# Per-batch padded layout of the transposed queries in the fused cross-attention and ternary FFN kernel: allocation, padding memset, PSUM evacuation and score matmul

A Trainium2 kernel in raw Bass, reviewed for correctness before it was run.

## The reference

~~~python
import numpy as np
import jax
import jax.numpy as jnp
def _softmax(x, axis=-1):
    return jax.nn.softmax(x, axis=axis)
def _gelu(x):
    return jax.nn.gelu(x, approximate=True)
def _silu(x):
    return jax.nn.silu(x)
def _sigmoid(x):
    return jax.nn.sigmoid(x)
def _layernorm(x, axis=-1, eps=1e-05):
    m = jnp.mean(x, axis=axis, keepdims=True)
    v = jnp.var(x, axis=axis, keepdims=True)
    return (x - m) / jnp.sqrt(v + eps)
def _scatter_add(tgt, idx, src, axis=0):
    return tgt.at[idx].add(src)
def _segment_sum(src, seg, n):
    return jax.ops.segment_sum(src, seg, n)
kernel_name = 'mk_xattn_ffn_d1_seqx_r8_2c07eb'
def setup_inputs(seed: int=0):
    np.random.seed(seed)
    _w = jnp.asarray
    def _rec_inputs():
        import jax
        import jax.numpy as jnp
        _rk = jax.random.key(seed)
        x = 7.22e-05 + 1 * jax.random.normal(jax.random.fold_in(_rk, 1), (16, 56, 256), jnp.float32)
        _lenS = 56 - jax.random.randint(jax.random.fold_in(_rk, 7), (16,), 0, max(1, 56 // 4) + 1, jnp.int32)
        _lenS2 = 1500 - jax.random.randint(jax.random.fold_in(_rk, 8), (16,), 0, max(1, 1500 // 4) + 1, jnp.int32)
        _ctx_512P = jax.random.normal(jax.random.fold_in(_rk, 11), (16, 16, 64), jnp.float32)
        _ctx_512c = jax.random.dirichlet(jax.random.fold_in(_rk, 511), 0.3 * jnp.ones((16,), jnp.float32), (16, 1500))
        _ctx_512t = jnp.einsum('bsk,bkd->bsd', _ctx_512c, _ctx_512P)
        _ctx_512t = _ctx_512t * jax.lax.rsqrt(jnp.mean(jnp.square(_ctx_512t)) + 1e-12) * 0.953939
        ctx_512 = -0.000514642 + 1.00011 * (_ctx_512t + 0.3 * jax.random.normal(jax.random.fold_in(_rk, 611), (16, 1500, 64), jnp.float32))
        return (x, ctx_512)
    x, ctx_512 = _rec_inputs()
    def _L0_xattn_setup():
        import jax, jax.numpy as jnp
        import numpy as np
        B, S, H, NH, L = (2, 256, 256, 16, 64)
        HD = H // NH
        key = jax.random.key(seed)
        k1, k2, k3, k4, k5 = jax.random.split(key, 5)
        scale = 0.02
        return {'q': jax.random.normal(k1, (B, S, H), dtype=jnp.float32), 'latent_kv': jax.random.normal(k2, (B, S, L), dtype=jnp.float32), 'Wq': jax.random.normal(k3, (H, H), dtype=jnp.float32) * scale, 'Wkv_expand': jax.random.normal(k4, (2 * H, L), dtype=jnp.float32) * scale, 'Wout': jax.random.normal(k5, (H, H), dtype=jnp.float32) * scale}
    _L0_xattn_all = _L0_xattn_setup()
    _L0_xattn_in = {k: v for k, v in _L0_xattn_all.items() if k in ('Wq', 'Wkv_expand', 'Wout')}
    del _L0_xattn_all
    def _L0_ffn_setup():
        import jax, jax.numpy as jnp
        import numpy as np
        EPS = 1e-05
        def _quant_weight(w):
            scale = jnp.mean(jnp.abs(w)) + EPS
            wq = jnp.clip(jnp.round(w / scale), -1.0, 1.0)
            return (wq, scale)
        def _quant_act(x):
            s = jnp.max(jnp.abs(x), axis=-1, keepdims=True) / 127.0 + EPS
            xq = jnp.clip(jnp.round(x / s), -128.0, 127.0)
            return (xq, s)
        def _qlinear(x, w):
            wq, ws = _quant_weight(w)
            xq, xs = _quant_act(x)
            y = jnp.einsum('bsi,oi->bso', xq, wq)
            return y * xs * ws
        key = jax.random.key(seed)
        k1, k2, k3, k4 = jax.random.split(key, 4)
        H, I = (256, 1024)
        x = jax.random.normal(k1, (4, 512, H), dtype=jnp.float32)
        w_gate = jax.random.normal(k2, (I, H), dtype=jnp.float32) * (1.0 / np.sqrt(H))
        w_up = jax.random.normal(k3, (I, H), dtype=jnp.float32) * (1.0 / np.sqrt(H))
        w_down = jax.random.normal(k4, (H, I), dtype=jnp.float32) * (1.0 / np.sqrt(I))
        return {'x': x, 'w_gate': w_gate, 'w_up': w_up, 'w_down': w_down}
    _L0_ffn_all = _L0_ffn_setup()
    _L0_ffn_in = {k: v for k, v in _L0_ffn_all.items() if k in ('w_gate', 'w_up', 'w_down')}
    del _L0_ffn_all
    return {'x': x, 'ctx_512': ctx_512, 'L0_xattn_Wq': _L0_xattn_in['Wq'], 'L0_xattn_Wkv_expand': _L0_xattn_in['Wkv_expand'], 'L0_xattn_Wout': _L0_xattn_in['Wout'], 'L0_ffn_w_gate': _L0_ffn_in['w_gate'], 'L0_ffn_w_up': _L0_ffn_in['w_up'], 'L0_ffn_w_down': _L0_ffn_in['w_down']}
def reference(x, ctx_512, L0_xattn_Wq, L0_xattn_Wkv_expand, L0_xattn_Wout, L0_ffn_w_gate, L0_ffn_w_up, L0_ffn_w_down):
    import jax
    import jax.numpy as jnp
    def _L0_xattn_ref(q, latent_kv, Wq, Wkv_expand, Wout):
        import jax, jax.numpy as jnp
        import numpy as np
        B, S, H, NH, L = (2, 256, 256, 16, 64)
        HD = H // NH
        b, sq, _ = q.shape
        sk = latent_kv.shape[1]
        qp = q @ Wq.T
        kv = latent_kv @ Wkv_expand.T
        k, v = jnp.split(kv, 2, axis=-1)
        qh = qp.reshape(b, sq, NH, HD).transpose(0, 2, 1, 3)
        kh = k.reshape(b, sk, NH, HD).transpose(0, 2, 1, 3)
        vh = v.reshape(b, sk, NH, HD).transpose(0, 2, 1, 3)
        inv_sqrt_d = 1.0 / jnp.sqrt(jnp.float32(HD))
        scores = jnp.einsum('bhqd,bhkd->bhqk', qh, kh) * inv_sqrt_d
        causal = jnp.tril(jnp.ones((sq, sk), dtype=bool))
        scores = jnp.where(causal, scores, jnp.finfo(scores.dtype).min)
        attn = jax.nn.softmax(scores, axis=-1)
        out = jnp.einsum('bhqk,bhkd->bhqd', attn, vh)
        out = out.transpose(0, 2, 1, 3).reshape(b, sq, H)
        return out @ Wout.T
    def _L0_ffn_ref(x, w_gate, w_up, w_down):
        import jax, jax.numpy as jnp
        import numpy as np
        EPS = 1e-05
        def _quant_weight(w):
            scale = jnp.mean(jnp.abs(w)) + EPS
            wq = jnp.clip(jnp.round(w / scale), -1.0, 1.0)
            return (wq, scale)
        def _quant_act(x):
            s = jnp.max(jnp.abs(x), axis=-1, keepdims=True) / 127.0 + EPS
            xq = jnp.clip(jnp.round(x / s), -128.0, 127.0)
            return (xq, s)
        def _qlinear(x, w):
            wq, ws = _quant_weight(w)
            xq, xs = _quant_act(x)
            y = jnp.einsum('bsi,oi->bso', xq, wq)
            return y * xs * ws
        gate = jax.nn.silu(_qlinear(x, w_gate))
        up = _qlinear(x, w_up)
        return _qlinear(gate * up, w_down)
    x = x + _L0_xattn_ref(_layernorm(x, axis=-1), ctx_512, L0_xattn_Wq, L0_xattn_Wkv_expand, L0_xattn_Wout)
    x = x + _L0_ffn_ref(_layernorm(x, axis=-1), L0_ffn_w_gate, L0_ffn_w_up, L0_ffn_w_down)
    return x
_drawn_inputs = setup_inputs
def setup_inputs(seed=0):
    import zlib
    import numpy as np
    out = dict(_drawn_inputs(seed))
    spreads = {}
    factors = {'L0_xattn_Wq': 62.609}
    for name, (base, spread) in spreads.items():
        noise = np.random.default_rng([zlib.crc32(name.encode()), seed]).standard_normal(out[name].shape)
        drawn = base * np.exp(spread * noise) if base else spread * noise
        out[name] = jnp.asarray(drawn.astype(out[name].dtype))
    for name, factor in factors.items():
        out[name] = (out[name] * factor).astype(out[name].dtype)
    return out
~~~

## The kernel before

This version read memory that it had not written, or went out of bounds:

~~~text
RuntimeError: Attempt to read data for sbuf tensor qT (id: 20) accessed memory that's partially uninitialized
~~~

~~~python
from contextlib import ExitStack
import concourse.bass as bass
from concourse import mybir
F32, BF16 = mybir.dt.float32, mybir.dt.bfloat16
ALU = mybir.AluOpType
ACT = mybir.ActivationFunctionType
AX_X = mybir.AxisListType.X
P = 128
EPS = 1e-5
NEG = -3.0e38
MAGIC = 1.5 * 2.0 ** 23
def xattn_ffn(nc, x, ctx_512, wq, wkv, wout, w_gate, w_up, w_down, out):
    B, S, C = x.shape
    L = ctx_512.shape[2]
    I = w_gate.shape[0]
    HD = 16
    NH = C // HD
    T = B * S
    NT = T // P
    HALVES = C // P
    HH = NH // HALVES
    NP = B // 2
    NU = NP * HALVES
    Q = 64
    HP = HH // 2
    CT = 2 * 2 * S
    KT = 4 * 2 * S
    NQC, NKC = T // CT, T // KT
    VB = 4
    NV = B // VB
    NC8 = I // P
    GC = 512
    NG = I // GC
    WN = I * C
    WF = WN // P
    PIECE = 512
    NPIECE = WF // PIECE
    SCALE = float(HD) ** -0.5
    assert T % P == 0 and S <= Q and HALVES == 2 and NG == 2 and KT <= 512 and NT == 7
    LAG_T, LAG_V = 3, 4
    OP0 = 8
    XT0 = OP0 + 2
    GU0 = 18
    HT0 = GU0 + 2
    SLOTS = HT0 + NT
    ABS0 = 3
    TERN0 = ABS0 + 3
    misc = {s: [] for s in range(-1, SLOTS)}
    misc[-1] = [("wkvT", 0), ("ctxT", 0), ("ctxT", 1), ("k", 0, 0), ("k", 0, 1), ("wqT", 0),
                ("xT", 0), ("xT", 1), ("q", 0)]
    misc[0] += [("k", 1, 0), ("k", 1, 1)]
    misc[1] += [("xT", 2), ("xT", 3)]
    misc[2] += [("q", 1)]
    misc[3] += [("v", 0), ("xT", 4), ("xT", 5)]
    misc[4] += [("woT", 0)]
    misc[5] += [("q", 2), ("xT", 6)]
    misc[6] += [("v", 1)]
    misc[7] += [("q", 3)]
    misc[9] += [("v", 2)]
    misc[13] += [("v", 3)]
    for w in range(3):
        misc[ABS0 + w + 1] += [("mean", w)]
        for k in range(2):
            misc[TERN0 + 4 + 2 * w + k] += [("wT", w, k)]
    for u in range(NU):
        misc[u + LAG_V] += [("pv", u)]
    for t in range(NT):
        misc[XT0 + 2 * t] += [("xqT", t)]
    misc_no = {}
    for s in range(-1, SLOTS):
        for job in misc[s]:
            misc_no[job] = len(misc_no)
    with ExitStack() as ctx:
        def sb(name, shape, dt=F32):
            return ctx.enter_context(nc.sbuf_tensor(name, shape, dt))
        def sem(name):
            return ctx.enter_context(nc.semaphore(name))
        x_sb = sb("x_sb", [P, NT, C])
        ctx_sb = sb("ctx_sb", [2 * S, NP, L])
        wq_sb = sb("wq_sb", [P, HALVES, C])
        wkv_sb = sb("wkv_sb", [P, 4, L])
        wo_sb = sb("wo_sb", [P, HALVES, C])
        wf_sb = sb("wf_sb", [P, 3, WF])
        xn_sb = sb("xn_sb", [P, 4, C])
        xnT = sb("xnT", [P, HALVES, T])
        wqT = sb("wqT", [P, HALVES, C])
        woT = sb("woT", [P, HALVES, C])
        wkvT = sb("wkvT", [L, 2 * C])
        ctxT = sb("ctxT", [L, T + Q - S])
        kT = sb("kT", [P, NKC, HALVES, KT])
        k_wide = sb("k_wide", [P, HALVES, HH, T])
        qT = sb("qT", [P, HALVES, T + Q - S])
        v_wide = sb("v_wide", [P, B, NH // 2, 2 * HD])
        soft = sb("soft", [P, 3, HH, S])
        p_norm = sb("p_norm", [P, 3, HH, Q])
        pT = sb("pT", [P, 2, HP, P])
        attnT = sb("attnT", [P, HALVES, T])
        mx = sb("mx", [P, 3, HH])
        den = sb("den", [P, 3, HH])
        rden = sb("rden", [P, 3, HH])
        ident = sb("ident", [P, P])
        ident_b = sb("ident_b", [P, P], BF16)
        sel2 = sb("sel2", [P, P], BF16)
        causal = sb("causal", [P, S], BF16)
        head_mask = sb("head_mask", [P, HH])
        minus_half = sb("minus_half", [P, 1])
        mean_w = sb("mean_w", [P, P])
        stats = sb("stats", [P, 2 * NT, 6])
        mv = sb("mv", [P, 2 * NT, 2])
        veps = sb("veps", [P, 2 * NT])
        rstd = sb("rstd", [P, 2 * NT])
        y_sb = sb("y_sb", [P, 2, C])
        y_int = sb("y_int", [P, 2, C])
        xq_b = sb("xq_b", [P, 2, C], BF16)
        xqT = sb("xqT", [P, NT, HALVES, P], BF16)
        amax = sb("amax", [P, 2, NT])
        s_tok = sb("s_tok", [P, 2, NT])
        r_tok = sb("r_tok", [P, 2, NT])
        s_out = sb("s_out", [P, 3, NT])
        asum = sb("asum", [P, 3])
        w_scale = sb("w_scale", [P, 3])
        w_thr = sb("w_thr", [P, 2, 3])
        pos = sb("pos", [P, 2, PIECE], BF16)
        neg = sb("neg", [P, 2, PIECE], BF16)
        tern = sb("tern", [P, 3, WF], BF16)
        wT = sb("wT", [P, 2, HALVES, I], BF16)
        wdT = sb("wdT", [P, NC8, C], BF16)
        kw = k_wide[:, :, :, :].rearrange("p a b c -> p (a b c)")
        g_sb = kw[:, 0:2 * I].rearrange("p (n i) -> p n i", n=2)
        h_sb = kw[:, 2 * I:5 * I].rearrange("p (n i) -> p n i", n=3)
        h_int = kw[:, 5 * I:7 * I].rearrange("p (n i) -> p n i", n=2)
        hq_b = kw[:, 7 * I:8 * I].bitcast(BF16).rearrange("p (n i) -> p n i", n=2)
        hT = kw[:, 8 * I:9 * I].bitcast(BF16).rearrange("p (n c t) -> p n c t", n=2, c=NC8)
        o_sb = kw[:, 9 * I:9 * I + NT * C].rearrange("p (t c) -> p t c", t=NT)
        banks = [ctx.enter_context(nc.psum_tensor(f"bank{i}", [P, 512], F32)) for i in range(8)]
        SC, TR, MI, OPB = banks[0:3], banks[3:5], banks[5:7], banks[7]
        x_parts = [(0, 2), (2, 4), (4, NT)]
        x_in = [sem(f"x_in{i}") for i in range(len(x_parts))]
        ctx_in, wkv_in, wq_in, wo_in = sem("ctx_in"), sem("wkv_in"), sem("wq_in"), sem("wo_in")
        wf_in = [sem(f"wf_in{i}") for i in range(3)]
        out_done = sem("out_done")
        const_ready = sem("const_ready")
        pads_ready = sem("pads_ready")
        dve_chain = sem("dve_chain")
        var_ready = sem("var_ready")
        rstd_ready = sem("rstd_ready")
        xn_ready = sem("xn_ready")
        kw_dve, kw_pool = sem("kw_dve"), sem("kw_pool")
        misc_written, misc_read = sem("misc_written"), sem("misc_read")
        scores_written, sub_ready = sem("scores_written"), sem("sub_ready")
        exp_ready, rden_ready, pn_ready = sem("exp_ready"), sem("rden_ready"), sem("pn_ready")
        tr_written, tr_read = sem("tr_written"), sem("tr_read")
        op_written, op_read = sem("op_written"), sem("op_read")
        y_ready = sem("y_ready")
        yint_ready = sem("yint_ready")
        xq_ready = sem("xq_ready")
        asum_ready = sem("asum_ready")
        posneg_ready, tern_ready = sem("posneg_ready"), sem("tern_ready")
        gu_written, silu_ready, h_ready = sem("gu_written"), sem("silu_ready"), sem("h_ready")
        gu_scale_ready = sem("gu_scale_ready")
        r_ready = sem("r_ready")
        hint_ready, hq_ready = sem("hint_ready"), sem("hq_ready")
        o_ready = sem("o_ready")
        CONSTS = ["ident", "minus_half", "head_mask", "sel2", "causal", "ident_b", "v_zero", "mean_w"]
        def const(eng, name):
            eng.wait_ge(const_ready, CONSTS.index(name) + 1)
        def x_part(t):
            return next(i for i, (a, b) in enumerate(x_parts) if a <= t < b)
        KW_DVE = [(hf, h) for hf in range(HALVES) for h in range(5)]
        KW_POOL = [(hf, h) for hf in range(HALVES) for h in range(5, HH)]
        x_v = x.rearrange("b s c -> (b s) c").rearrange("(t p) c -> p t c", p=P)
        out_v = out.rearrange("b s c -> (b s) c").rearrange("(t p) c -> p t c", p=P)
        block = ctx.enter_context(nc.Block())
        @block.sync
        def _(sp):
            for i, (a, b) in enumerate(x_parts):
                sp.dma_start(x_sb[:, a:b, :], x_v[:, a:b, :]).then_inc(x_in[i], 16)
                if i == 0:
                    sp.dma_start(wq_sb[:, :, :], wq.rearrange("(o p) c -> p o c", p=P)).then_inc(wq_in, 16)
            sp.dma_start(wo_sb[:, :, :], wout.rearrange("(o p) c -> p o c", p=P)).then_inc(wo_in, 16)
            for i, w in enumerate((w_gate, w_up, w_down)):
                sp.dma_start(wf_sb[:, i, :].rearrange("p (a c) -> p a c", c=w.shape[1]),
                             w.rearrange("(a p) c -> p a c", p=P)).then_inc(wf_in[i], 16)
            for t in range(NT):
                sp.wait_ge(o_ready, t + 1)
                sp.dma_start(out_v[:, t, :], o_sb[:, t, :]).then_inc(out_done, 16)
            sp.wait_ge(out_done, 16 * NT)
        @block.gpsimd
        def _(pool):
            def done(ins):
                ins.then_inc(const_ready, 1)
            def diagonal(ap, base, cols):
                return nc.gpsimd.affine_select(out=ap, in_=ap, compare_op=ALU.not_equal, fill=1.0, base=base,
                                               pattern=[[-1, cols]], channel_multiplier=1)
            own = sem("pool_chain")
            n = [0]
            def link(ins):
                n[0] += 1
                ins.then_inc(own, 1)
                pool.wait_ge(own, n[0])
            link(nc.gpsimd.memset(ident[:, :], 0.0))
            done(diagonal(ident[:, :], 0, P))
            done(nc.gpsimd.memset(minus_half[:, :], -0.5))
            link(nc.gpsimd.memset(head_mask[:, :], 1.0))
            link(nc.gpsimd.affine_select(out=head_mask[:, :], in_=head_mask[:, :], compare_op=ALU.is_ge, fill=0.0,
                                         base=0, pattern=[[-HD, HH]], channel_multiplier=1))
            done(nc.gpsimd.affine_select(out=head_mask[:, :], in_=head_mask[:, :], compare_op=ALU.is_ge, fill=0.0,
                                         base=HD - 1, pattern=[[HD, HH]], channel_multiplier=-1))
            link(nc.gpsimd.memset(sel2[:, :], 0.0))
            link(diagonal(sel2[:, :], 0, P))
            done(diagonal(sel2[:, :], Q, P))
            link(nc.gpsimd.memset(causal[:, :], 0.0))
            done(nc.gpsimd.affine_select(out=causal[:, :], in_=causal[:, :], compare_op=ALU.is_ge, fill=NEG,
                                         base=0, pattern=[[-1, S]], channel_multiplier=1))
            link(nc.gpsimd.memset(ident_b[:, :], 0.0))
            done(diagonal(ident_b[:, :], 0, P))
            def power(i):
                pool.wait_ge(var_ready, i + 1)
                nc.gpsimd.tensor_tensor(rstd[:, i:i + 1], veps[:, i:i + 1], minus_half[:, :],
                                        ALU.pow).then_inc(rstd_ready, 1)
            def widen(c, part):
                pool.wait_ge(misc_read, misc_no[("k", c, HALVES - 1)] + 1)
                for hf, h in part:
                    nc.gpsimd.tensor_scalar(k_wide[:, hf, h, KT * c:KT * c + KT], kT[:, c, hf, :],
                                            head_mask[:, h:h + 1], 1.0, ALU.mult, ALU.mult).then_inc(kw_pool, 1)
            power(0)
            power(1)
            done(nc.gpsimd.memset(v_wide[:, :, :, :], 0.0))
            widen(0, KW_POOL)
            power(2)
            power(3)
            done(nc.gpsimd.memset(mean_w[:, :], 1.0 / WN))
            for s in range(SLOTS):
                u = s - 1
                if 0 <= u < NU:
                    pool.wait_ge(rden_ready, u + 1)
                    if u >= 3:
                        pool.wait_ge(tr_written, u - 2)
                    nc.gpsimd.tensor_tensor(p_norm[:, u % 3, :, 0:S], soft[:, u % 3, :, :],
                                            rden[:, u % 3, :, None].to_broadcast([P, HH, S]),
                                            ALU.mult).then_inc(pn_ready, 1)
                if s < 3:
                    power(4 + s)
                if 1 <= s <= 3:
                    widen(1, KW_POOL[2 * s - 2:2 * s])
                t, odd = divmod(s - OP0, 2)
                if 0 <= t < NT:
                    if not odd:
                        power(NT + t)
                    else:
                        pool.wait_ge(y_ready, t + 1)
                        if t >= 2:
                            pool.wait_ge(misc_written, misc_no[("xqT", t - 2)] + 1)
                        nc.gpsimd.tensor_scalar(y_int[:, t % 2, :], y_sb[:, t % 2, :], r_tok[:, 0, t:t + 1], MAGIC,
                                                ALU.mult, ALU.add).then_inc(yint_ready, 1)
                        pool.wait_ge(yint_ready, t + 1)
                        nc.gpsimd.tensor_scalar(xq_b[:, t % 2, :], y_int[:, t % 2, :], 1.0, -MAGIC,
                                                ALU.mult, ALU.add).then_inc(xq_ready, 1)
                for i in range(3 * NPIECE):
                    if s == TERN0 + i // 2:
                        pool.wait_ge(posneg_ready, i + 1)
                        w, c = divmod(i, NPIECE)
                        nc.gpsimd.tensor_tensor(tern[:, w, PIECE * c:PIECE * c + PIECE], pos[:, i % 2, :],
                                                neg[:, i % 2, :], ALU.subtract).then_inc(tern_ready, 1)
                t = s - GU0
                if 0 <= t < NT:
                    pool.wait_ge(r_ready, t + 1)
                    nc.gpsimd.tensor_scalar(h_int[:, t % 2, :], h_sb[:, t % 3, :], r_tok[:, 1, t:t + 1], MAGIC,
                                            ALU.mult, ALU.add).then_inc(hint_ready, 1)
                    pool.wait_ge(hint_ready, t + 1)
                    if t >= 2:
                        pool.wait_ge(tr_written, NU + t - 1)
                    nc.gpsimd.tensor_scalar(hq_b[:, t % 2, :], h_int[:, t % 2, :], 1.0, -MAGIC,
                                            ALU.mult, ALU.add).then_inc(hq_ready, 1)
        @block.scalar
        def _(act):
            act.dma_start(wkv_sb[:, :, :], wkv.rearrange("(o p) c -> p o c", p=P)).then_inc(wkv_in, 16)
            for par in range(2):
                act.dma_start(ctx_sb[S * par:S * par + S, :, :],
                              ctx_512[par:B:2, 0:S, :].rearrange("b k l -> k b l")).then_inc(ctx_in, 16)
            def copy(dst, src, scale=1.0, bias=0.0):
                return nc.scalar.activation(dst, src, ACT.Copy, scale=scale, bias=bias)
            def read_misc(job):
                n = misc_no[job]
                kind, i = job[0], job[1]
                bank = MI[n % 2]
                act.wait_ge(misc_written, n + 1)
                if kind == "wkvT":
                    last = copy(wkvT[:, :], bank[0:L, :])
                elif kind == "ctxT":
                    last = copy(ctxT[:, KT * i:KT * i + KT], bank[0:L, 0:KT])
                elif kind == "k":
                    last = copy(kT[:, i, job[2], :], bank[:, 0:KT])
                elif kind in ("wqT", "woT"):
                    last = copy((wqT if kind == "wqT" else woT)[:, :, :],
                                bank[:, :].rearrange("p (i o) -> p i o", i=HALVES))
                elif kind == "xT":
                    last = copy(xnT[:, :, P * i:P * i + P], bank[:, 0:C].rearrange("p (i o) -> p i o", i=HALVES))
                elif kind == "q":
                    last = copy(qT[:, :, CT * i:CT * i + CT],
                                bank[:, 0:2 * CT].rearrange("p (i o) -> p i o", i=HALVES), scale=SCALE)
                elif kind == "v":
                    const(act, "v_zero")
                    for par in range(2):
                        r = slice(Q * par, Q * par + Q)
                        last = copy(v_wide[r, VB * i:VB * i + VB, :, HD * par:HD * par + HD],
                                    bank[r, :].rearrange("p (b h d) -> p b h d", b=VB, d=HD))
                elif kind == "mean":
                    last = copy(w_scale[:, i:i + 1], bank[:, 0:1], bias=EPS)
                elif kind == "pv":
                    p, hf = divmod(i, HALVES)
                    last = copy(attnT[:, hf, 2 * S * p:2 * S * p + 2 * S], bank[:, 0:2 * S])
                elif kind == "wT":
                    k = job[2]
                    b16 = bank[:, :].bitcast(BF16)
                    if i < 2:
                        last = copy(wT[:, i, k, :], b16)
                    else:
                        last = copy(wdT[:, :, P * k:P * k + P], b16.rearrange("p (c o) -> p c o", o=P))
                elif kind == "xqT":
                    last = copy(xqT[:, i, :, :], bank[:, 0:P].bitcast(BF16).rearrange("p (i o) -> p i o", i=HALVES))
                last.then_inc(misc_read, 1)
            for job in misc[-1]:
                read_misc(job)
            for s in range(SLOTS):
                for job in misc[s]:
                    read_misc(job)
                u = s - LAG_T
                if 0 <= u < NU:
                    act.wait_ge(tr_written, u + 1)
                    if u >= 2:
                        act.wait_ge(misc_written, misc_no[("pv", u - 2)] + 1)
                    copy(pT[:, u % 2, :, :], TR[u % 2][:, :].rearrange("p (j q) -> p j q", j=HP)).then_inc(tr_read, 1)
                if s < NU:
                    act.wait_ge(sub_ready, s + 1)
                    nc.scalar.activation(soft[:, s % 3, :, :], soft[:, s % 3, :, :], ACT.Exp).then_inc(exp_ready, 1)
                w = s - ABS0
                if 0 <= w < 3:
                    act.wait_ge(wf_in[w], 16)
                    nc.scalar.activation(tern[:, w, :], wf_sb[:, w, :], ACT.Abs,
                                         accum_out=asum[:, w:w + 1]).then_inc(asum_ready, 1)
                t = s - HT0
                if 0 <= t < NT:
                    act.wait_ge(tr_written, NU + t + 1)
                    if t >= 2:
                        act.wait_ge(op_written, NT + t - 1)
                    n = NU + t
                    copy(hT[:, t % 2, :, :],
                         TR[n % 2][:, :].bitcast(BF16).rearrange("p (j q) -> p j q", j=NC8)).then_inc(tr_read, 1)
                t = s - GU0
                if 0 <= t < NT:
                    act.wait_ge(gu_scale_ready, t + 1)
                    for c in range(NG):
                        j = 4 * t + 2 * c
                        act.wait_ge(gu_written, j + 1)
                        if t >= 2:
                            act.wait_ge(h_ready, NG * (t - 2) + c + 1)
                        nc.scalar.activation(g_sb[:, t % 2, GC * c:GC * c + GC], SC[j % 3][:, :], ACT.Silu,
                                             scale=s_out[:, 0, t:t + 1]).then_inc(silu_ready, 1)
        @block.vector
        def _(dve):
            chain = [0]
            def link(ins):
                chain[0] += 1
                ins.then_inc(dve_chain, 1)
                dve.wait_ge(dve_chain, chain[0])
            nc.vector.memset(qT[:, :, T:], 0.0)
            nc.vector.memset(ctxT[:, T:], 0.0)
            nc.vector.memset(p_norm[:, :, :, S:], 0.0).then_inc(pads_ready, 1)
            def moments(i, t):
                link(nc.vector.bn_stats(stats[:, i, :], x_sb[:, t, :]))
                link(nc.vector.bn_aggr(mv[:, i, :], stats[:, i, :]))
                nc.vector.tensor_scalar(veps[:, i:i + 1], mv[:, i, 1:2], EPS, None, ALU.add).then_inc(var_ready, 1)
            def normalise(i, t, dst):
                dve.wait_ge(rstd_ready, i + 1)
                return nc.vector.tensor_scalar(dst, x_sb[:, t, :], mv[:, i, 0:1], rstd[:, i:i + 1],
                                               ALU.subtract, ALU.mult)
            def ln1_moments(t):
                dve.wait_ge(x_in[x_part(t)], 16)
                moments(t, t)
            def ln1(t):
                if t >= 4:
                    dve.wait_ge(misc_written, misc_no[("xT", t - 4)] + 1)
                normalise(t, t, xn_sb[:, t % 4, :]).then_inc(xn_ready, 1)
            def widen(c, part):
                const(dve, "head_mask")
                dve.wait_ge(misc_read, misc_no[("k", c, HALVES - 1)] + 1)
                for hf, h in part:
                    nc.vector.tensor_scalar(k_wide[:, hf, h, KT * c:KT * c + KT], kT[:, c, hf, :],
                                            head_mask[:, h:h + 1], None, ALU.mult).then_inc(kw_dve, 1)
            ln1_moments(0)
            ln1_moments(1)
            ln1(0)
            ln1(1)
            ln1_moments(2)
            ln1_moments(3)
            widen(0, KW_DVE)
            ln1(2)
            ln1(3)
            for s in range(SLOTS):
                u = s
                if u < NU:
                    sc = SC[u % 3][:, 0:HH * S].rearrange("p (h k) -> p h k", h=HH)
                    dve.wait_ge(scores_written, u + 1)
                    link(nc.vector.tensor_reduce(mx[:, u % 3, :], sc, axis=AX_X, op=ALU.max))
                    if u >= 3:
                        dve.wait_ge(pn_ready, u - 2)
                    nc.vector.tensor_tensor(soft[:, u % 3, :, :], sc, mx[:, u % 3, :, None].to_broadcast([P, HH, S]),
                                            ALU.subtract).then_inc(sub_ready, 1)
                u = s - 1
                if 0 <= u < NU:
                    dve.wait_ge(exp_ready, u + 1)
                    link(nc.vector.tensor_reduce(den[:, u % 3, :], soft[:, u % 3, :, :], axis=AX_X, op=ALU.add))
                    nc.vector.reciprocal(rden[:, u % 3, :], den[:, u % 3, :]).then_inc(rden_ready, 1)
                if s < 3:
                    ln1_moments(4 + s)
                    ln1(4 + s)
                if 1 <= s <= 5:
                    widen(1, KW_DVE[2 * s - 2:2 * s])
                t, odd = divmod(s - OP0, 2)
                if 0 <= t < NT:
                    if not odd:
                        dve.wait_ge(op_written, t + 1)
                        nc.vector.tensor_tensor(x_sb[:, t, :], OPB[:, 0:C], x_sb[:, t, :],
                                                ALU.add).then_inc(op_read, 1)
                        dve.wait_ge(op_read, t + 1)
                        moments(NT + t, t)
                    else:
                        if t >= 2:
                            dve.wait_ge(yint_ready, t - 1)
                        link(normalise(NT + t, t, y_sb[:, t % 2, :]))
                        link(nc.vector.tensor_reduce(amax[:, 0, t:t + 1], y_sb[:, t % 2, :], axis=AX_X, op=ALU.max,
                                                     apply_absolute_value=True))
                        link(nc.vector.tensor_scalar(s_tok[:, 0, t:t + 1], amax[:, 0, t:t + 1], 1.0 / 127.0, EPS,
                                                     ALU.mult, ALU.add))
                        nc.vector.reciprocal(r_tok[:, 0, t:t + 1], s_tok[:, 0, t:t + 1]).then_inc(y_ready, 1)
                        dve.wait_ge(misc_read, misc_no[("mean", 1)] + 1)
                        nc.vector.tensor_scalar(s_out[:, 0:2, t], w_scale[:, 0:2], s_tok[:, 0, t:t + 1], None,
                                                ALU.mult).then_inc(gu_scale_ready, 1)
                for i in range(3 * NPIECE):
                    if s == TERN0 + i // 2:
                        w, c = divmod(i, NPIECE)
                        if c == 0:
                            dve.wait_ge(misc_read, misc_no[("mean", w)] + 1)
                            link(nc.vector.tensor_scalar(w_thr[:, 0, w:w + 1], w_scale[:, w:w + 1], 0.5, None,
                                                         ALU.mult))
                            link(nc.vector.tensor_scalar(w_thr[:, 1, w:w + 1], w_scale[:, w:w + 1], -0.5, None,
                                                         ALU.mult))
                        if i >= 2:
                            dve.wait_ge(tern_ready, i - 1)
                        src = wf_sb[:, w, PIECE * c:PIECE * c + PIECE]
                        nc.vector.tensor_scalar(pos[:, i % 2, :], src, w_thr[:, 0, w:w + 1], None, ALU.is_gt)
                        nc.vector.tensor_scalar(neg[:, i % 2, :], src, w_thr[:, 1, w:w + 1], None,
                                                ALU.is_lt).then_inc(posneg_ready, 1)
                t = s - GU0
                if 0 <= t < NT:
                    for c in range(NG):
                        j = 4 * t + 2 * c + 1
                        cols = slice(GC * c, GC * c + GC)
                        dve.wait_ge(gu_written, j + 1)
                        dve.wait_ge(silu_ready, NG * t + c + 1)
                        if t >= 3 and c == 0:
                            dve.wait_ge(hint_ready, t - 2)
                        nc.vector.scalar_tensor_tensor(h_sb[:, t % 3, cols], SC[j % 3][:, :], s_out[:, 1, t:t + 1],
                                                       g_sb[:, t % 2, cols], ALU.mult, ALU.mult).then_inc(h_ready, 1)
                    dve.wait_ge(h_ready, NG * (t + 1))
                    link(nc.vector.tensor_reduce(amax[:, 1, t:t + 1], h_sb[:, t % 3, :], axis=AX_X, op=ALU.max,
                                                 apply_absolute_value=True))
                    link(nc.vector.tensor_scalar(s_tok[:, 1, t:t + 1], amax[:, 1, t:t + 1], 1.0 / 127.0, EPS,
                                                 ALU.mult, ALU.add))
                    nc.vector.tensor_tensor(s_out[:, 2, t:t + 1], s_tok[:, 1, t:t + 1], w_scale[:, 2:3], ALU.mult)
                    nc.vector.reciprocal(r_tok[:, 1, t:t + 1], s_tok[:, 1, t:t + 1]).then_inc(r_ready, 1)
                t = s - HT0
                if 0 <= t < NT:
                    dve.wait_ge(op_written, NT + t + 1)
                    nc.vector.scalar_tensor_tensor(o_sb[:, t, :], OPB[:, 0:C], s_out[:, 2, t:t + 1], x_sb[:, t, :],
                                                   ALU.mult, ALU.add).then_inc(o_ready, 1)
        @block.tensor
        def _(pe):
            def mm(*a, **k):
                return nc.tensor.matmul(*a, **k)
            def write_misc(job):
                n = misc_no[job]
                kind, i = job[0], job[1]
                bank = MI[n % 2]
                if n >= 2:
                    pe.wait_ge(misc_read, n - 1)
                if kind == "wkvT":
                    const(pe, "ident")
                    pe.wait_ge(wkv_in, 16)
                    for o in range(4):
                        last = nc.tensor.transpose(bank[0:L, P * o:P * o + P], wkv_sb[:, o, :], ident[:, :])
                elif kind == "ctxT":
                    pe.wait_ge(ctx_in, 32)
                    for j in range(4):
                        last = nc.tensor.transpose(bank[0:L, 2 * S * j:2 * S * j + 2 * S], ctx_sb[:, 4 * i + j, :],
                                                   ident[0:2 * S, 0:2 * S])
                elif kind == "k":
                    hf = job[2]
                    pe.wait_ge(misc_read, misc_no[("ctxT", i)] + 1)
                    last = mm(bank[:, 0:KT], wkvT[:, P * hf:P * hf + P], ctxT[:, KT * i:KT * i + KT],
                              start=True, stop=True)
                elif kind in ("wqT", "woT"):
                    pe.wait_ge(wq_in if kind == "wqT" else wo_in, 16)
                    w = wq_sb if kind == "wqT" else wo_sb
                    for a in range(HALVES):
                        for o in range(HALVES):
                            last = nc.tensor.transpose(bank[:, C * a + P * o:C * a + P * o + P],
                                                       w[:, o, P * a:P * a + P], ident[:, :])
                elif kind == "xT":
                    pe.wait_ge(xn_ready, i + 1)
                    for a in range(HALVES):
                        last = nc.tensor.transpose(bank[:, P * a:P * a + P], xn_sb[:, i % 4, P * a:P * a + P],
                                                   ident[:, :])
                elif kind == "q":
                    t = (CT * (i + 1) - 1) // P
                    pe.wait_ge(misc_read, misc_no[("xT", t)] + 1)
                    for o in range(HALVES):
                        for a in range(HALVES):
                            last = mm(bank[:, CT * o:CT * o + CT], wqT[:, a, P * o:P * o + P],
                                      xnT[:, a, CT * i:CT * i + CT], start=(a == 0), stop=(a == HALVES - 1))
                elif kind == "v":
                    if i == 0:
                        pe.wait_ge(pads_ready, 1)
                    pe.wait_ge(misc_read, misc_no[("ctxT", NKC - 1)] + 1)
                    wv = wkvT[:, C:2 * C].rearrange("l (h e d) -> l e h d", e=2, d=HD)
                    for b in range(VB):
                        c0 = S * (VB * i + b)
                        for par in range(2):
                            last = mm(bank[Q * par:Q * par + Q, P * b:P * b + P], ctxT[:, c0:c0 + Q], wv[:, par, :, :],
                                      start=True, stop=True)
                elif kind == "mean":
                    const(pe, "mean_w")
                    pe.wait_ge(asum_ready, i + 1)
                    last = mm(bank[:, 0:1], mean_w[:, :], asum[:, i:i + 1], start=True, stop=True)
                elif kind == "pv":
                    p, hf = divmod(i, HALVES)
                    pe.wait_ge(tr_read, i + 1)
                    pe.wait_ge(misc_read, misc_no[("v", 2 * p // VB)] + 1)
                    for par in range(2):
                        for j in range(HP):
                            last = mm(bank[32 * j:32 * j + 32, S * par:S * par + S],
                                      v_wide[:, 2 * p + par, HP * hf + j, :], pT[:, i % 2, j, Q * par:Q * par + S],
                                      start=True, stop=True)
                elif kind == "wT":
                    k = job[2]
                    pe.wait_ge(tern_ready, NPIECE * (i + 1))
                    const(pe, "ident_b")
                    b16 = bank[:, :].bitcast(BF16)
                    for c in range(NC8):
                        c0 = C * c + P * k if i < 2 else I * k + P * c
                        last = nc.tensor.transpose(b16[:, P * c:P * c + P], tern[:, i, c0:c0 + P], ident_b[:, :])
                elif kind == "xqT":
                    pe.wait_ge(xq_ready, i + 1)
                    b16 = bank[:, 0:P].bitcast(BF16)
                    for a in range(HALVES):
                        last = nc.tensor.transpose(b16[:, P * a:P * a + P], xq_b[:, i % 2, P * a:P * a + P],
                                                   ident_b[:, :])
                last.then_inc(misc_written, 1)
            def scores(u):
                p, hf = divmod(u, HALVES)
                bank = SC[u % 3]
                if u >= 3:
                    pe.wait_ge(sub_ready, u - 2)
                if u == 0:
                    const(pe, "causal")
                    pe.wait_ge(pads_ready, 1)
                if p % 2 == 0 and hf == 0:
                    pe.wait_ge(misc_read, misc_no[("q", p // 2)] + 1)
                if p % 4 == 0 and hf == 0:
                    pe.wait_ge(kw_dve, len(KW_DVE) * (p // 4 + 1))
                    pe.wait_ge(kw_pool, len(KW_POOL) * (p // 4 + 1))
                out_ = bank[:, 0:HH * S].rearrange("p (h k) -> p h k", h=HH)
                mm(out_, sel2[:, :], causal[:, None, :].to_broadcast([P, HH, S]), start=True, stop=False)
                for par in range(2):
                    c0 = S * (2 * p + par)
                    last = mm(out_[Q * par:Q * par + Q, :, :], qT[:, hf, c0:c0 + Q], k_wide[:, hf, :, c0:c0 + S],
                              start=False, stop=True)
                last.then_inc(scores_written, 1)
            def gate_up(t):
                for c in range(NG):
                    for w in range(2):
                        j = 4 * t + 2 * c + w
                        if j == 0:
                            pe.wait_ge(sub_ready, NU)
                            pe.wait_ge(misc_read, misc_no[("wT", 1, 1)] + 1)
                        if j >= 3:
                            pe.wait_ge((silu_ready, h_ready)[(j - 3) % 2], (j - 3) // 2 + 1)
                        if c == 0 and w == 0:
                            pe.wait_ge(misc_read, misc_no[("xqT", t)] + 1)
                        for a in range(HALVES):
                            last = mm(SC[j % 3][:, :], xqT[:, t, a, :], wT[:, w, a, GC * c:GC * c + GC],
                                      start=(a == 0), stop=(a == HALVES - 1))
                        last.then_inc(gu_written, 1)
            for job in misc[-1]:
                write_misc(job)
            for s in range(SLOTS):
                if s < NU:
                    scores(s)
                u = s - LAG_T
                if 0 <= u < NU:
                    pe.wait_ge(pn_ready, u + 1)
                    if u >= 2:
                        pe.wait_ge(tr_read, u - 1)
                    for j in range(HP):
                        last = nc.tensor.transpose(TR[u % 2][:, P * j:P * j + P],
                                                   p_norm[:, u % 3, 2 * j:2 * j + 2, :].rearrange("p h k -> p (h k)"),
                                                   ident[:, :])
                    last.then_inc(tr_written, 1)
                for job in misc[s]:
                    write_misc(job)
                t, odd = divmod(s - OP0, 2)
                if 0 <= t < NT and not odd:
                    need = (P * (t + 1) - 1) // (2 * S)
                    pe.wait_ge(misc_read, misc_no[("pv", HALVES * need + 1)] + 1)
                    pe.wait_ge(misc_read, misc_no[("woT", 0)] + 1)
                    if t >= 1:
                        pe.wait_ge(op_read, t)
                    for a in range(HALVES):
                        last = mm(OPB[:, 0:C], attnT[:, a, P * t:P * t + P], woT[:, a, :],
                                  start=(a == 0), stop=(a == HALVES - 1))
                    last.then_inc(op_written, 1)
                t = s - GU0
                if 0 <= t < NT:
                    gate_up(t)
                t = s - HT0
                if 0 <= t < NT:
                    n = NU + t
                    pe.wait_ge(hq_ready, t + 1)
                    pe.wait_ge(tr_read, n - 1)
                    b16 = TR[n % 2][:, :].bitcast(BF16)
                    for c in range(NC8):
                        last = nc.tensor.transpose(b16[:, P * c:P * c + P], hq_b[:, t % 2, P * c:P * c + P],
                                                   ident_b[:, :])
                    last.then_inc(tr_written, 1)
                    pe.wait_ge(tr_read, n + 1)
                    if t == 0:
                        pe.wait_ge(op_read, NT)
                        pe.wait_ge(misc_read, misc_no[("wT", 2, 1)] + 1)
                    else:
                        pe.wait_ge(o_ready, t)
                    for c in range(NC8):
                        last = mm(OPB[:, 0:C], hT[:, t % 2, c, :], wdT[:, c, :], start=(c == 0), stop=(c == NC8 - 1))
                    last.then_inc(op_written, 1)
_INS = ["x", "ctx_512", "L0_xattn_Wq", "L0_xattn_Wkv_expand", "L0_xattn_Wout",
        "L0_ffn_w_gate", "L0_ffn_w_up", "L0_ffn_w_down"]
_OUTS = [((16, 56, 256), "float32")]
def kernel(**inputs):
    import numpy as _np
    import concourse.bacc as _bacc
    from concourse import mybir as _mybir
    from concourse.bass_utils import run_bass_kernel_spmd as _run
    nc = _bacc.Bacc("TRN2", target_bir_lowering=False, num_devices=1)
    arrays, args = {}, []
    for name in _INS:
        a = _np.ascontiguousarray(inputs[name])
        arrays[f"in_{name}_dram"] = a
        args.append(nc.dram_tensor(f"in_{name}_dram", a.shape, _mybir.dt.from_np(a.dtype), kind="ExternalInput").ap())
    for i, (shape, dtype) in enumerate(_OUTS):
        dt = _mybir.dt.from_np(_np.dtype(dtype))
        args.append(nc.dram_tensor(f"out_{i}_dram", shape, dt, kind="ExternalOutput").ap())
    xattn_ffn(nc, *args)
    r = _run(nc, [arrays], core_ids=[0])
    return r.results[0]["out_0_dram"]
~~~

## The change

Each batch holds 56 queries, but the score matmul uses a 64-wide stationary block so that two batches fill 128 PSUM partitions. The transposed queries now get a 64-wide slot per batch. The evacuation of each query chunk writes the first 56 columns, and a memset at the start zeroes the last 8. Every score matmul then reads only its own batch's block, so no read runs into a query chunk that the software pipeline produces later.

~~~diff
--- before.py
+++ after.py
@@ -88,9 +88,9 @@
         wkvT = sb("wkvT", [L, 2 * C])
         ctxT = sb("ctxT", [L, T + Q - S])
         kT = sb("kT", [P, NKC, HALVES, KT])
         k_wide = sb("k_wide", [P, HALVES, HH, T])
-        qT = sb("qT", [P, HALVES, T + Q - S])
+        qT = sb("qT", [P, HALVES, B, Q])
         v_wide = sb("v_wide", [P, B, NH // 2, 2 * HD])
         soft = sb("soft", [P, 3, HH, S])
         p_norm = sb("p_norm", [P, 3, HH, Q])
         pT = sb("pT", [P, 2, HP, P])
@@ -296,10 +296,10 @@
                                 bank[:, :].rearrange("p (i o) -> p i o", i=HALVES))
                 elif kind == "xT":
                     last = copy(xnT[:, :, P * i:P * i + P], bank[:, 0:C].rearrange("p (i o) -> p i o", i=HALVES))
                 elif kind == "q":
-                    last = copy(qT[:, :, CT * i:CT * i + CT],
-                                bank[:, 0:2 * CT].rearrange("p (i o) -> p i o", i=HALVES), scale=SCALE)
+                    last = copy(qT[:, :, 4 * i:4 * i + 4, 0:S],
+                                bank[:, 0:2 * CT].rearrange("p (i b q) -> p i b q", i=HALVES, q=S), scale=SCALE)
                 elif kind == "v":
                     const(act, "v_zero")
                     for par in range(2):
                         r = slice(Q * par, Q * par + Q)
@@ -363,9 +363,9 @@
             def link(ins):
                 chain[0] += 1
                 ins.then_inc(dve_chain, 1)
                 dve.wait_ge(dve_chain, chain[0])
-            nc.vector.memset(qT[:, :, T:], 0.0)
+            nc.vector.memset(qT[:, :, :, S:], 0.0)
             nc.vector.memset(ctxT[:, T:], 0.0)
             nc.vector.memset(p_norm[:, :, :, S:], 0.0).then_inc(pads_ready, 1)
             def moments(i, t):
                 link(nc.vector.bn_stats(stats[:, i, :], x_sb[:, t, :]))
@@ -573,9 +573,9 @@
                 out_ = bank[:, 0:HH * S].rearrange("p (h k) -> p h k", h=HH)
                 mm(out_, sel2[:, :], causal[:, None, :].to_broadcast([P, HH, S]), start=True, stop=False)
                 for par in range(2):
                     c0 = S * (2 * p + par)
-                    last = mm(out_[Q * par:Q * par + Q, :, :], qT[:, hf, c0:c0 + Q], k_wide[:, hf, :, c0:c0 + S],
+                    last = mm(out_[Q * par:Q * par + Q, :, :], qT[:, hf, 2 * p + par, :], k_wide[:, hf, :, c0:c0 + S],
                               start=False, stop=True)
                 last.then_inc(scores_written, 1)
             def gate_up(t):
                 for c in range(NG):
~~~

## The check

The check is the build for the chip, then a run in the instruction-level simulator with its race detector on. The run must end, and the outputs must be finite and agree with the reference within bounds. The ways it can end:

A. it passes
B. a data race: two accesses to the same memory (SBUF, PSUM or DRAM) that nothing orders, a PSUM bank conflict among them
C. a semaphore race: a wait that different increments can meet, or an increment or clear that is not ordered with a wait and can change what the wait sees
D. deadlock or hang: instructions wait on each other for ever, whether the build finds the cycle, the simulator stops, or the run times out
E. NaN or inf turns up in an output or on the way
F. wrong values: finite, but they differ from the reference by more than the check allows
G. a read of memory that was never written or still holds another tile's data, or an access out of bounds
H. the build refuses the kernel: no space, an operand or instruction that the hardware rules do not allow, or a check of the builder such as low-precision accumulation
I. the chip stops the program with an error

## The review, before the run

**The changed code**
- Old fault: at `u=2`, `par=1`, columns 168..231 reached past chunk 0, which ends at 224, while `("q", 1)` is issued only after `scores(2)`. The new read `qT[:, hf, 2 * p + par, :]` stays in one batch. Columns 0:56 come from ACT and 56:64 from the memset.
- Shapes: the bank holds 448 = 2·4·56 columns, so `(i b q)` gives b=4 and matches `4 * i:4 * i + 4`.
- Order: PE waits on `pads_ready` at `u == 0`, and on `misc_read` for `("q", p // 2)`. Batches 2p and 2p+1 lie in chunk p//2. ACT and DVE write disjoint columns.
- Space: the tensors sum to about 212,016 bytes per partition. The Trainium skill's "SBUF — State Buffer" page leaves about 208 KiB (212,992). It is tight but should fit.

**The rest, which the old run did not reach past about slot 2**
- MI banks: job n waits `misc_read >= n-1`, and both engines walk `misc` in the same order. Safe.
- TR, `pT`, `p_norm`, `soft`: each reuse waits on its last reader (`tr_read`, `pv` written, `tr_written`, `pn_ready`). Safe.
- Pad rows and columns: zero queries give a uniform softmax, and zero `p_norm` pads cancel the neighbour's V rows. The `ctxT` tail is zeroed. Safe.
- Output projection: `need` gives pv 3, 5, 7, 9, 11, 13, 15, each evacuated one slot earlier. Safe.
- Ternary path: pieces finish in slots 7, 9 and 11; `wT` starts in slots 10, 12 and 14. Strict thresholds match round-half-even at 0.5. Safe.
- Each semaphore has one producer, or a wait for the full DMA count. No semaphore race found.
- `k_wide` reuse: the first `g_sb` write waits `gu_written`, which follows all scores on PE. Safe.

**The place of least trust: PE and ACT from slot `HT0 = 20`**

The two engines order the FFN stages differently within a slot. PE runs `gate_up(t)` first and then the `hq_b` transposes that raise `tr_written`. ACT runs the `hT` copy first, behind `act.wait_ge(tr_written, NU + t + 1)`, and the Silu after it.

Three SC banks serve four gate/up products per token tile, so the last product of a tile needs the first one evacuated:
- Slot 18, `gate_up(0)`: j=3 waits `silu_ready >= 1`. ACT has no `hT` work yet, so it passes.
- Slot 19, `gate_up(1)`: j=7 waits `silu_ready >= 3`. This also passes.
- Slot 20, `gate_up(2)`: j=8, 9 and 10 wait `h_ready >= 3`, `silu_ready >= 4` and `h_ready >= 4`, all met by slot 19's work. j=11 reuses `SC[2]` from j=8 and waits `silu_ready >= 5`.

The fifth Silu is t=2, c=0, in ACT's slot 20. Before it, ACT waits `tr_written >= 17`. The attention transposes supply exactly 16 increments. The seventeenth comes from PE's transposes for t=0, which stand after `gate_up(2)` in PE's stream. PE therefore waits for ACT's Silu, and ACT waits for PE's transposes.

No other engine breaks the cycle. DVE stops in its slot 20 at `silu_ready >= 5`. Pool stops at `r_ready >= 3`. SP stops at `o_ready >= 1`. Tiles 0 and 1 already have their `hq_b`, but PE never reaches the transposes.

Issuing the Silu block before the `hT` copy on ACT, or the transposes before `gate_up` on PE, would remove this cycle. The query change does not touch it; it only lets the run get that far.

**Numerics**

The masked score of -3e38 stays finite after the max subtraction, and integer bf16 products are exact. Nothing found that fails before slot 20.

A 4%, B 3%, C 1%, D 85%, E 1%, F 2%, G 2%, H 2%, I 0%

Forecast: D.

## The result

The version deadlocked.

~~~text
DeadlockException: Deadlock detected!
simulate(): machine quiescent with 12 timeline(s) still parked — deadlock:
  core 0 I-1736: parked on DeviceAcquire { device: Engine { engine: PE, component: WAIT_STAGE }, role: OTHER, parts: DeviceParts { mask: 65535, mode: 0 } }
  core 0 I-1736: parked on SemWait { wait: SyncWait { sync_type: semaphore, id: 137, ant_name: Some("silu_ready"), wait_mode: sem_ge_imm, wait_value: Some(5), wait_reg: None }, receive_overhead_ns: 29 }
  core 0 I-1737: parked on DeviceAcquire { device: Engine { engine: PE, component: WAIT_STAGE }, role: OTHER, parts: DeviceParts { mask: 65535, mode: 0 } }
  core 0 I-1739: parked on DeviceAcquire { device: Engine { engine: PE, component: WAIT_STAGE }, role: OTHER, parts: DeviceParts { mask: 65535, mode: 0 } }
  core 0 I-259: parked on SemWait { wait: SyncWait { sync_type: semaphore, id: 140, ant_name: Some("r_ready"), wait_mode: sem_ge_imm, wait_value: Some(3), wait_reg: None }, receive_overhead_ns: 35 }
  core 0 I-261: parked on DeviceAcquire { device: Engine { engine: Pool, component: WAIT_STAGE }, role: OTHER, parts: DeviceParts { mask: 65535, mode: 0 } }
  core 0 I-506: parked on SemWait { wait: SyncWait { sync_type: semaphore, id: 126, ant_name: Some("tr_written"), wait_mode: sem_ge_imm, wait_value: Some(17), wait_reg: None }, receive_overhead_ns: 8 }
  core 0 I-509: parked on DeviceAcquire { device: Engine { engine: Activation, component: WAIT_STAGE }, role: OTHER, parts: DeviceParts { mask: 65535, mode: 0 } }
  core 0 I-61: parked on SemWait { wait: SyncWait { sync_type: semaphore, id: 143, ant_name: Some("o_ready"), wait_mode: sem_ge_imm, wait_value: Some(1), wait_reg: None }, receive_overhead_ns: 0 }
  core 0 I-995: parked on SemWait { wait: SyncWait { sync_type: semaphore, id: 137, ant_name: Some("silu_ready"), wait_mode: sem_ge_imm, wait_value: Some(5), wait_reg: None }, receive_overhead_ns: 7 }
  core 0 I-997: parked on DeviceAcquire { device: Engine { engine: DVE, component: WAIT_STAGE }, role: OTHER, parts: DeviceParts { mask: 65535, mode: 0 } }
  Core 0: ACT waits for PE, PE waits for ACT.
  Core 0: ACT is stuck at I-506 (Activation, kernel.py:282): tr_written (Sem126) is 16 and must be >= 17. PE I-1747 (Matmult, kernel.py:633) would add 1, but comes 10 instructions after I-1736, where PE is stuck; 6 more instructions would add to it.
  Core 0: PE is stuck at I-1736 (Matmult, kernel.py:481): silu_ready (Sem137) is 4 and must be >= 5. ACT I-510 (Activation, kernel.py:358) would add 1, but comes 2 instructions after I-506, where ACT is stuck; 9 more instructions would add to it.
[cut]
~~~

## The repair

A later version passed the same check. Against the failing version:

~~~diff
--- before.py
+++ after.py
@@ -339,14 +339,6 @@
                     act.wait_ge(wf_in[w], 16)
                     nc.scalar.activation(tern[:, w, :], wf_sb[:, w, :], ACT.Abs,
                                          accum_out=asum[:, w:w + 1]).then_inc(asum_ready, 1)
-                t = s - HT0
-                if 0 <= t < NT:
-                    act.wait_ge(tr_written, NU + t + 1)
-                    if t >= 2:
-                        act.wait_ge(op_written, NT + t - 1)
-                    n = NU + t
-                    copy(hT[:, t % 2, :, :],
-                         TR[n % 2][:, :].bitcast(BF16).rearrange("p (j q) -> p j q", j=NC8)).then_inc(tr_read, 1)
                 t = s - GU0
                 if 0 <= t < NT:
                     act.wait_ge(gu_scale_ready, t + 1)
@@ -357,6 +349,14 @@
                             act.wait_ge(h_ready, NG * (t - 2) + c + 1)
                         nc.scalar.activation(g_sb[:, t % 2, GC * c:GC * c + GC], SC[j % 3][:, :], ACT.Silu,
                                              scale=s_out[:, 0, t:t + 1]).then_inc(silu_ready, 1)
+                t = s - HT0
+                if 0 <= t < NT:
+                    act.wait_ge(tr_written, NU + t + 1)
+                    if t >= 2:
+                        act.wait_ge(op_written, NT + t - 1)
+                    n = NU + t
+                    copy(hT[:, t % 2, :, :],
+                         TR[n % 2][:, :].bitcast(BF16).rearrange("p (j q) -> p j q", j=NC8)).then_inc(tr_read, 1)
         @block.vector
         def _(dve):
             chain = [0]
~~~

## Which parts matter

Each of these was run through the same check:

- only the part of the repair at lines 342 to 349 (from `t = s - HT0`) of the failing version: deadlocked, as before
- only the part of the repair at lines 360 to 360 (from `@block.vector`) of the failing version: deadlocked, as before

## Why

The fault is the order of two blocks inside one slot. ACT and PE order them in opposite ways.

**Code order on each engine, slot `s = 20`** (`GU0 = 18`, `HT0 = GU0 + 2`)
- ACT: the `t = s - HT0` block stands first. It begins with `act.wait_ge(tr_written, NU + t + 1)` and copies `hT`. The `t = s - GU0` block with the Silu that raises `silu_ready` stands after it.
- PE: `gate_up(t)` stands first. The `hq_b` transposes that end in `last.then_inc(tr_written, 1)` stand after it.

**ACT's wait.** `NU` is 16, and the attention transposes raise `tr_written` once per unit, so they give exactly 16. In slot 20 the `hT` block has t=0 and needs 17. The seventeenth comes from PE's transposes for t=0, behind `gate_up(2)`. The tool agrees: `tr_written (Sem126) is 16 and must be >= 17`.

**PE's wait.** `gate_up(2)` issues j = 8, 9, 10, 11 into three banks, `SC[j % 3]`. Bank 2 is used by j=8 and again by j=11. The guard `pe.wait_ge((silu_ready, h_ready)[(j - 3) % 2], (j - 3) // 2 + 1)` gives `silu_ready >= 5` for j=11. Tiles 0 and 1 supplied four Silu increments. The fifth is tile 2, c=0, in ACT's slot 20, below the `hT` copy.

ACT therefore waits for a PE instruction that stands after PE's stop, and PE waits for an ACT instruction that stands after ACT's stop. DVE (`silu_ready >= 5`), Pool (`r_ready >= 3`) and SP (`o_ready >= 1`) are stopped behind the cycle. Slots 18 and 19 escape because the `hT` block has no tile there yet.

**The repair** moves the `hT` block below the Silu block on ACT. The fifth Silu needs `gu_written >= 9`, which j=8 gives, so it runs. j=11 can then issue, the transposes bring `tr_written` to 17, and the copy follows. No wait was dropped or weakened, so this cures the cycle and does not silence the check.

**Both halves are needed; the runs decide this.**
- Insertion alone still deadlocks: the first copy remains above the Silu, so the cycle is intact.
- Deletion alone still deadlocks. By the code, `tr_read` would then stop at 16, while PE waits `pe.wait_ge(tr_read, n + 1)` with n=16 before the down projection. The tool text of that run is not shown, so this stopping point is derived only.

The `qT` lines have nothing to do with the deadlock. The opposed order was already in the earlier version, whose run ended first on the read of `qT`.

Moving PE's transposes above `gate_up(t)` instead should also break this cycle. Not run.

## On a chip

The chip would hang too, since the cycle lies in the kernel's own semaphore waits: the Trainium skill's "PSUM — Partial Sum Buffer" page says that ScalarE's queue is strict FIFO and that matmuls start and complete in program order, so neither engine can step past its wait. The Trainium skill's "Debugging Trainium Hangs" page lists an unsatisfiable set of semaphore waits among the causes of a hang, which the runtime reports, once the execution timeout has passed, as a timeout or as status 1204. No chip run is shown.

## The review in hindsight

The forecast was right and named the cycle that the tool reported: `silu_ready` 4 against 5 on PE, `tr_written` 16 against 17 on ACT, with DVE, Pool and SP stopped at the values it gave.

The deciding step was to leave the changed lines and compare the block order within one slot on both engines, from `HT0 = 20` on. It then counted: "Three SC banks serve four gate/up products per token tile, so the last product of a tile needs the first one evacuated". That turned a difference in order into a real dependency at j=11.

Counting `tr_written` over the attention phase closed the other side: sixteen increments from attention, the seventeenth only after `gate_up(2)`. Of the two reorderings it proposed, the one on ACT is the repair that passed. The one on PE has not been run.

## What to carry to other kernels

When a run stops early on one fault, a fix to that fault can expose code that this run never executed, so review the unreached slots as if they were new. In a hand-scheduled pipeline, write down the block order within one slot for each engine and check the first slot where two stages overlap, and each later slot where a further wait begins. If one stage has more products per tile than there are banks, and each product fills a bank of its own, the engine that fills the banks needs an evacuation in the middle of its block. That evacuation must not stand behind a wait on something the filling engine does later.
